# A change to a kernel

A Trainium2 kernel in raw Bass. Each change is traced through the code before it is run; then its result is given, and at the end why.

## The inputs

From the reference program:

~~~python
kernel_name = 'mk_vit_tower_d2_tok_img1024_r4_d8ce14'
~~~

The reference program's inputs, by name, type and shape:

~~~text
x: float32 [16, 3, 96, 96]
L0_tok_W_lin: float32 [256, 768]
L0_tok_b_lin: float32 [256]
L0_tok_class_token: float32 [1, 1, 256]
L0_tok_position_embeddings: float32 [1, 37, 256]
L0_attn_w_q: float32 [256, 1024]
L0_attn_w_k: float32 [256, 1024]
L0_attn_w_v: float32 [256, 1024]
L0_attn_w_o: float32 [1024, 256]
L0_attn_rel_bias_table: float32 [32, 16]
L0_ffn_router_w: float32 [7, 256]
L0_ffn_w_gate: float32 [7, 256, 1024]
L0_ffn_w_up: float32 [7, 256, 1024]
L0_ffn_w_down: float32 [7, 1024, 256]
L0_ffn_sw_gate: float32 [1, 256, 1024]
L0_ffn_sw_up: float32 [1, 256, 1024]
L0_ffn_sw_down: float32 [1, 1024, 256]
L1_attn_W_delta: float32 [256, 256]
L1_attn_b_delta: float32 [256]
L1_attn_W_value: float32 [256, 256]
L1_attn_b_value: float32 [256]
L1_ffn_W_r: float32 [256, 256]
L1_ffn_W_k: float32 [256, 256]
L1_ffn_W_v: float32 [256, 256]
L1_ffn_mu_r: float32 [256]
L1_ffn_mu_k: float32 [256]
~~~

## The kernel

This version passes the check below. Parts that the changes do not touch are left out, as marked.

~~~python
import math
from contextlib import ExitStack
import numpy as np
import concourse.bass as bass
from concourse import mybir
F32 = mybir.dt.float32
F32R = mybir.dt.float32r
ACT = mybir.ActivationFunctionType
ALU = mybir.AluOpType
AX = mybir.AxisListType
P = 128
B = 16
# ... lines 13 to 16 left out
N = B * T
D = 256
KD = D // P
# ... lines 20 to 23 left out
INNER = HEADS * DH
HP = INNER // P
HID = 1024
KH = HID // P
E = 7
NX = E + 1
C = 2
NC = N // C
# ... lines 32 to 36 left out
TT = NT // P
# ... lines 38 to 40 left out
SLOTS = 256
ST = SLOTS // P
W1 = KD * HID
# ... lines 44 to 59 left out
def pat(a, off, *dims):
    return bass.AP(a.tensor, a.offset + off, [list(a.ap[0])] + [list(d) for d in dims])
def vit_tower(nc, patches, w_lin, par, const, table, w_q, w_k, w_v, w_o, w_gate, w_up, w_down, w_l1, rconst, out):
    ctx = ExitStack()
    with ctx:
        def sb(name, cols, dt=F32):
            return ctx.enter_context(nc.sbuf_tensor(name, [P, cols], dt))
        def sem(name):
            return ctx.enter_context(nc.semaphore(name))
        ws = sb("w_stage", 3 * W1)
        vreg = sb("v_region", PAIRS * INNER)
        hT = sb("hT", KD * N)
        xnf = sb("xn_f32", KD * NT)
        xc = sb("x_centred", KD * N)
# ... lines 74 to 78 left out
        sreg = sb("s_region", 3072)
# ... lines 80 to 85 left out
        ones = sb("ones_over_d", P)
        zero = sb("zeros", P)
        small = sb("small", 24)
        wh = sb("w_hi", 3 * W1, F32R)
        wl = sb("w_lo", 3 * W1, F32R)
# ... lines 91 to 108 left out
        G = KD * SLOTS
# ... lines 110 to 133 left out
        row_f, tok_w = vreg[:, r1 + 41:r1 + 56], vreg[:, r1 + 56:r1 + 66]
        L1AT = (HID // 2, HID + HID // 2, W1 + HID // 2, W1 + HID + HID // 2)
        def last_part(i):
            if i < 4:
                return wh[:, L1AT[i]:L1AT[i] + KD * D], wl[:, L1AT[i]:L1AT[i] + KD * D]
            x_h, x_l = xg(NX)
            return x_h[:, 0:KD * D], x_l[:, 0:KD * D]
# ... lines 141 to 147 stand in the diff
        XT = [(0, 4, 7, 0), (4, 8, 7, 0), (8, 10, 6, 0)]
        assert XT[-1][1] == TT * KD
        LG0, POS0, CNT0 = 0, 48, 96
        count_i = ctx.enter_context(nc.sbuf_tensor("count_i", [P, 1], mybir.dt.int32))
        row_i = ctx.enter_context(nc.sbuf_tensor("row_i", [P, 3 * TT], mybir.dt.uint32))
        s = {n: sem(n) for n in (
            "d_par d_const d_table d_l1 d_out "
            "const_set pad_set mask_set bias_mm bias_ev d_bias tok_hi tok_lo tok_mm cls_set h_ready "
# ... lines 156 to 166 stand in the diff
        d_w = [sem(f"d_w{i}") for i in range(3)]
        w_hi = [sem(f"w_hi{i}") for i in range(3)]
        w_lo = [sem(f"w_lo{i}") for i in range(3)]
        HALVES = ("g0", "u0", "g1", "u1")
        PARTS = HALVES + ("dn",)
        d_e = {n: sem(f"d_{n}") for n in PARTS}
        hi_e = {n: sem(f"hi_{n}") for n in PARTS}
        lo_e = {n: sem(f"lo_{n}") for n in PARTS}
# ... lines 175 to 177 left out
        def bank(k, cols=512, off=0):
            return ps[:, k, off:off + cols]
        def chunk(a, c, width=N):
            return pat(a, c * NC, [width, KD], [1, NC])
        def piece(a, n, rows=KH):
            if n == "dn":
                return a[:, 2 * W1:2 * W1 + rows * D]
            return pat(a[:], (n[0] == "u") * W1 + int(n[1]) * (HID // 2), [HID, KD], [1, HID // 2])
# ... lines 186 to 189 left out
        def v_bank(pair, n):
            return 2 * (pair % 2) + n if pair < PPC else 2 + n
# ... lines 192 to 198 stand in the diff
            for i in range(3):
                for o, x, n in ((wlin_s, w_lin, KF * D // 3), (patch_s, patches, PW // 3)):
# ... lines 201 to 212 left out
            sp.dma_start(part(2).rearrange("p (k n) -> p k n", k=HP), rows(w_o, HP)).then_inc(d_w[2], 16)
# ... lines 214 to 216 left out
                sp.dma_start(pat(bias[b2 * T:(b2 + 1) * T, :], b2 * T, [T2, HEADS], [1, T]),
                             bias_q[0:T, :].rearrange("p (h k) -> p h k", h=HEADS)).then_inc(s["d_bias"], 16)
# ... lines 219 to 227 stand in the diff
                    sp.dma_start(piece(ws, n, rows).rearrange("p (k n) -> p k n", k=rows),
                                 w_down[x].rearrange("(k p) n -> p k n", p=P)[:, 0:rows, :]).then_inc(d_e[n], 16)
                else:
                    w, j = (w_gate if n[0] == "g" else w_up), int(n[1])
                    sp.dma_start(piece(ws, n),
                                 w[x].rearrange("(k p) n -> p k n", p=P)[:, :, j * (HID // 2):(j + 1) * (HID // 2)]
                                 ).then_inc(d_e[n], 16)
            def reload(n, e, rows=KH):
                sp.wait_ge(lo_e[n], e)
# ... lines 237 to 246 stand in the diff
            for n in HALVES:
                reload(n, 1)
            reload("dn", 1)
            sp.wait_ge(s["d_rows"], 16 * 2 * TT)
            sp.dma_start(x_rows[:, 0:G].rearrange("p (s n) -> p s n", s=ST),
                         xrows[0:SLOTS, :].rearrange("(s p) n -> p s n", p=P)).then_inc(s["d_x1"], 16)
            sp.dma_start(x_rows[:, G:E * G].rearrange("p (s n) -> p s n", n=D),
                         xrows[SLOTS:E * SLOTS, :].rearrange("(s p) n -> p s n", p=P)).then_inc(s["d_x2"], 16)
# ... lines 255 to 266 left out
            for c in range(C):
# ... lines 268 to 271 left out
                sp.dma_start(out.rearrange("(m p) n -> p m n", p=P)[:, :, c * NC:(c + 1) * NC],
                             chunk(tmp[5], c)).then_inc(s["d_out"], 16)
            sp.wait_ge(s["d_out"], 16 * C)
        @block.gpsimd
        def _(pool):
            g = nc.gpsimd
            g.memset(ones[:], 1.0 / D).then_inc(s["const_set"], 1)
            g.memset(zero[:], 0.0).then_inc(s["const_set"], 1)
# ... lines 280 to 283 left out
            def half_low(n, e):
                pool.wait_ge(hi_e[n], e + 1)
                g.tensor_tensor(piece(wl, n), piece(ws, n), piece(wh, n).bitcast(F32),
                                ALU.subtract).then_inc(lo_e[n], 1)
            def down_low(e, rows=KH):
                pool.wait_ge(hi_e["dn"], e + 1)
                g.tensor_tensor(piece(wl, "dn", rows), piece(ws, "dn", rows), piece(wh, "dn", rows).bitcast(F32),
                                ALU.subtract).then_inc(lo_e["dn"], 1)
            r = slice(W1 + W1 // 2, 2 * W1)
            pool.wait_ge(w_hi[1], 1)
            g.tensor_tensor(wl[:, r], ws[:, r], wh[:, r].bitcast(F32), ALU.subtract).then_inc(s["up_lo"], 1)
            for t in range(2 * HP + 1):
                if t < 2 * HP:
                    pool.wait_ge(s["maxed"], t + 1)
                    sc = pat(sreg[0:T2, :], (t % 3) * SC, [T2, 8], [1, T2])
                    g.tensor_tensor(sc, sc, pat(stat[0:T2, :], (t % 3) * 24, [1, 8], [0, T2]),
                                    ALU.subtract).then_inc(s["shifted"], 1)
                if t >= 1:
                    u = t - 1
                    pool.wait_ge(s["recip"], u + 1)
# ... lines 304 to 312 stand in the diff
                n = tokens(t)
                for k in range(2):
                    g.indirect_dma_start(xrows, bass.IndirectOffsetOnAxis(ap=row_i[0:n, k * TT + t:k * TT + t + 1], axis=0),
                                         xt_f[0:n, t * D:(t + 1) * D], None).then_inc(s["d_rows"], 16)
            half_low("u0", 1)
            half_low("u1", 1)
            down_low(1)
            pool.wait_ge(s["count_set"], 1)
            with pool.If(pool.value_load(count_i[0:1, 0:1]) <= SLOTS):
                for e in range(1, E):
                    half_low("u0", e + 1)
                    half_low("u1", e + 1)
                    down_low(e + 1)
                def fetch(t):
                    n = tokens(t)
                    for k, o in ((0, back0), (1, back1)):
# ... lines 329 to 335 stand in the diff
                    fetch(t)
                half_low("u0", NX)
                fetch(TT - 1)
                down_low(NX, KH // 2)
# ... lines 340 to 345 left out
            with pool.Else():
                def dense_expert(e):
                    def weigh(u):
                        pool.wait_ge(s["gate_mul"], e * 16 + (u + 1 - BACK))
# ... lines 350 to 353 left out
                    def low(u):
                        pool.wait_ge(s["hid_hi"], e * 16 + (u + 1 - BACK))
                        g.tensor_tensor(hid_l[:, (u % 4) * NC:(u % 4 + 1) * NC],
                                        wprod_b[:, (u % 2) * NC:(u % 2 + 1) * NC],
                                        hid_h[:, (u % 4) * NC:(u % 4 + 1) * NC].bitcast(F32),
                                        ALU.subtract).then_inc(s["hid_lo"], 1)
# ... lines 360 to 387 left out
        def _(act):
            a = nc.scalar
            def log_exp_tables():
                a.preload_act_table_set("natural_log_exp_and_others")
# ... lines 392 to 400 left out
            def preload(func, j):
                a.activation(small[:, 8 + j:9 + j], eps[:, 0:1], func)
            def square(L, c):
                act.wait_ge(s["ln_xc"], 2 * L + c + 1)
                a.activation(chunk(sq[:], c), chunk(xc[:], c), ACT.Square).then_inc(s["ln_sq"], 1)
            def root(L, c):
                r = rstd[:, c * NC:(c + 1) * NC]
                act.wait_ge(s["ln_var"], 2 * L + c + 1)
                a.activation(r, bank(var_bank(L, c), NC), ACT.Ln, bias=eps[:, 0:1]).then_inc(s["ln_log"], 1)
                act.wait_ge(s["ln_log"], 2 * L + c + 1)
                a.activation(r, r, ACT.Exp, scale=-0.5).then_inc(s["ln_rs"], 1)
            def high(L, c):
                act.wait_ge(s["ln_xn"], 2 * L + c + 1)
                a.activation(chunk(xh[:], c, NT), chunk(xnf[:], c, NT), ACT.Copy).then_inc(s["ln_hi"], 1)
# ... lines 415 to 442 left out
            def k_evac(n):
# ... lines 444 to 447 left out
                a.activation(kb[:, (hp % 2) * N + c * NC:(hp % 2) * N + (c + 1) * NC], bank(qk_bank(n) + 1, NC),
                             ACT.Copy).then_inc(s["k_ev"], 1)
# ... lines 450 to 452 left out
            for t in range(2 * HP + 2):
                if t >= 2:
# ... lines 455 to 458 left out
                    a.activation(pat(ptb[0:T2, :], (v % 2) * SC, [SC // 2, 2], [1, SC // 2]),
                                 pat(ps[0:T2, 2, :], 0, [512, 2], [1, SC // 2]), ACT.Copy).then_inc(s["pt_ev"], 1)
# ... lines 461 to 469 left out
                if t < 2 * HP:
                    act.wait_ge(s["shifted"], t + 1)
                    sc = sreg[0:T2, (t % 3) * SC:(t % 3 + 1) * SC]
                    a.activation(sc, sc, ACT.Exp).then_inc(s["expd"], 1)
                if t >= 2:
                    act.wait_ge(s["ctx_mm"], v + 1)
                    hp, c = v // 2, v % 2
                    a.activation(ctx_h[:, hp * N + c * NC:hp * N + (c + 1) * NC], bank(4 + v % 2, NC),
                                 ACT.Copy).then_inc(s["ctx_hi"], 1)
            act.dma_start(rcb, rconst).then_inc(s["d_rc"], 16)
# ... lines 480 to 497 stand in the diff
                if not (isinstance(e, int) and e == 0 and u < 2):
                    act.wait_ge(s["gate_mul"], done + (u - 1))
                a.activation(silu_b[:, (u % 2) * NC:(u % 2 + 1) * NC], bank(2 * (u % 2), NC),
                             ACT.Silu).then_inc(s["silu_ok"], 1)
            def shared_high(u):
                act.wait_ge(s["gate_mul"], u + 1)
                if u >= 4:
                    act.wait_ge(s["dn_mm"], u - 3)
                a.activation(hid_h[:, (u % 4) * NC:(u % 4 + 1) * NC], prod_b[:, (u % 2) * NC:(u % 2 + 1) * NC],
                             ACT.Copy).then_inc(s["hid_hi"], 1)
            def tokens_copy(i):
                n0, n1, b, o = XT[i]
                act.wait_ge(s["xt_mm"], i + 1)
                a.activation(xt_f[:, n0 * P:n1 * P], bank(b, (n1 - n0) * P, o), ACT.Copy).then_inc(s["xt_ok"], 1)
# ... lines 512 to 528 stand in the diff
                a.activation(xg(e)[0], src, ACT.Copy).then_inc(s["g_xh"], 1)
            rows_high(1)
            act.wait_ge(s["gu_mm"], FRONT)
            piece_high("g1", 1)
            piece_high("u1", 1)
            act.wait_ge(s["dn_mm"], FRONT)
            piece_high("dn", 1)
            def last_high():
                act.wait_ge(s["d_l1"], 16)
                for i in range(5):
                    r = slice(i * KD * D, (i + 1) * KD * D)
                    a.activation(last_part(i)[0], l1_s[:, r], ACT.Copy).then_inc(s["l1_hi"], 1)
            def back_silu(i):
                act.wait_ge(s["b_mm"], i + 1)
                a.activation(silu_k[:, (i % 2) * NC:(i % 2 + 1) * NC], bank(2 * (i % 2), NC),
                             ACT.Silu).then_inc(s["b_silu"], 1)
            def back_high(i):
                act.wait_ge(s["b_mul"], i + 1)
                a.activation(bh_h[:, i * NC:(i + 1) * NC], prod_k[:, (i % 2) * NC:(i % 2 + 1) * NC],
                             ACT.Copy).then_inc(s["b_hi"], 1)
            def scale_second(t):
                n = tokens(t)
                act.wait_ge(d_back[t], 32)
                a.activation(back1[0:n, t * D:(t + 1) * D], back1[0:n, t * D:(t + 1) * D], ACT.Copy,
                             scale=tok_w[0:n, TT + t:TT + t + 1]).then_inc(s["r_scaled"], 1)
# ... lines 554 to 562 left out
            def dense_expert(e):
                def high(u):
                    act.wait_ge(s["weighted"], e * 16 + (u - 13))
                    act.wait_ge(s["dn_mm"], e * 16 + (u - 3 - BACK))
                    a.activation(hid_h[:, (u % 4) * NC:(u % 4 + 1) * NC], wprod_b[:, (u % 2) * NC:(u % 2 + 1) * NC],
                                 ACT.Copy).then_inc(s["hid_hi"], 1)
# ... lines 569 to 574 left out
            with act.If(act.value_load(count_i[0:1, 0:1]) <= SLOTS):
                def gathered_expert(e):
                    x, final = e - 1, e == E
                    def silu(i):
                        act.wait_ge(s["g_mm"], x * 4 + (i + 1))
                        a.activation(pat(silu_g, (i % 2) * G, [SLOTS, 2], [1, SLOTS]),
                                     pat(bank(2 * (i % 2)), 0, [512, 2], [1, SLOTS]), ACT.Silu).then_inc(s["g_silu"], 1)
                    def high(i):
                        act.wait_ge(s["g_mul"], x * 4 + (i + 1))
                        a.activation(gh_h[:, i * G:(i + 1) * G], prod_g[:, (i % 2) * G:(i % 2 + 1) * G],
                                     ACT.Copy).then_inc(s["g_hi"], 1)
# ... lines 586 to 606 left out
                    o = (e % 2) * G
                    a.activation(y_s[:, o:o + D], bank(4, D), ACT.Copy).then_inc(s["y_ok"], 1)
                    act.wait_ge(s["y_ok"], 2 * e)
                    y0 = YLAST if final else x * SLOTS
# ... lines 611 to 616 stand in the diff
                for e in range(1, NX):
                    gathered_expert(e)
                back((3, 4))
            with act.Else():
                def all_high(e):
                    act.wait_ge(s["gate_mul"], e * 16 - BACK)
                    for n in HALVES:
# ... lines 624 to 629 stand in the diff
                    dense_expert(e)
                act.wait_ge(s["gate_mul"], NX * 16 - BACK)
                piece_high("g0", NX)
                piece_high("u0", NX)
                act.wait_ge(s["dn_mm"], NX * 16 - BACK)
                piece_high("dn", NX, KH // 2)
# ... lines 636 to 643 left out
            def previous(c):
                act.wait_ge(s["ln_xn"], 8 + 2 * c)
                for k in (1, 0):
                    for m in range(KD):
                        j = 2 * k + m
                        a.activation(pat(tmp[(4, 1)[k]], m * N + c * NC, [T, BC], [1, T]),
                                     pat(xnf[:], m * XW + c * BC * (T + 1), [T + 1, BC], [1, T]),
                                     ACT.Copy, scale=small[:, 4 + j:5 + j]).then_inc(s["mix_mul"], 1)
            def mix_high(c):
                for k in (1, 0):
                    act.wait_ge(s["mix_ok"], 4 * c + 4 - 2 * k)
                    a.activation(chunk((xh[:, 0:KD * N], xk_h)[k], c), chunk(tmp[2 + k], c),
                                 ACT.Copy).then_inc(s["mix_hi"], 1)
# ... lines 657 to 679 left out
        def _(dve):
            v = nc.vector
            chain = [0]
            def link(ins):
                chain[0] += 1
                ins.then_inc(s["dve_chain"], 1)
                dve.wait_ge(s["dve_chain"], chain[0])
            def sub(o, x, hi):
                return v.tensor_tensor(o, x, hi.bitcast(F32), ALU.subtract)
            def w_low(p, n):
                return sub(wl[:, p * W1:p * W1 + n], ws[:, p * W1:p * W1 + n],
                           wh[:, p * W1:p * W1 + n]).then_inc(w_lo[p], 1)
            for i in range(3):
                for j, (o, x, h, n) in enumerate(((wl, wlin_s, wh, KF * D // 3), (patch_l, patch_s, patch_h, PW // 3))):
                    r = slice(i * n, (i + 1) * n)
                    dve.wait_ge(s["tok_hi"], 2 * i + j + 1)
                    sub(o[:, r], x[:, r], h[:, r]).then_inc(s["tok_lo"], 1)
# ... lines 697 to 703 left out
            for i, (m, c) in enumerate(MC):
                dve.wait_ge(s["tok_mm"], i + 1)
                v.scalar_tensor_tensor(out=pat(hT[:], m * N + c * NC + 1, [T, BC], [1, NP]),
                                       in0=bank(4 + i, NPC).rearrange("p (b n) -> p b n", b=BC),
                                       scalar=pb[:, PB_BLIN + m:PB_BLIN + m + 1],
                                       in1=pat(pb[:], PB_POS + m * T + 1, [0, BC], [1, NP]),
# ... lines 710 to 716 stand in the diff
                v.tensor_tensor(chunk(xnf[:], c, NT), chunk(xc[:], c), pat(rstd[:], c * NC, [0, KD], [1, NC]),
                                ALU.mult).then_inc(s["ln_xn"], 1)
            def low(L, c):
                dve.wait_ge(s["ln_hi"], 2 * L + c + 1)
                sub(chunk(xl[:], c, NT), chunk(xnf[:], c, NT), chunk(xh[:], c, NT)).then_inc(s["ln_lo"], 1)
            def norm(L):
                centre(L, 0)
# ... lines 724 to 744 left out
            for t in range(2 * HP + 3):
                if t < 2 * HP:
# ... lines 747 to 751 left out
                    v.tensor_tensor(pat(sc, 0, [PPC * T2, 2], [T2, PPC], [1, T2]),
                                    pat(ps[0:T2, 0, :], 0, [512, 2], [T2, PPC], [1, T2]),
                                    pat(bias[0:T2, :], 2 * hp * T2, [T2, 2], [0, PPC], [1, T2]),
                                    ALU.add).then_inc(s["sc_ev"], 1)
                    dve.wait_ge(s["sc_ev"], t + 1)
                    v.tensor_reduce(stat[0:T2, (t % 3) * 24:(t % 3) * 24 + 8], sc.rearrange("p (g k) -> p g k", g=8),
                                    AX.X, ALU.max).then_inc(s["maxed"], 1)
# ... lines 759 to 761 left out
                if 1 <= t <= 2 * HP:
# ... lines 763 to 765 left out
                    v.tensor_reduce(sm, pat(sreg[0:T2, :], (u % 3) * SC, [T2, 8], [1, T2]),
                                    AX.X, ALU.add).then_inc(s["summed"], 1)
# ... lines 768 to 772 left out
                if t >= 3:
# ... lines 774 to 777 left out
                    sub(ctx_l[:, r], bank(4 + u % 2, NC), ctx_h[:, r]).then_inc(s["ctx_lo"], 1)
            def piece_low(n, e):
                dve.wait_ge(hi_e[n], e + 1)
                sub(piece(wl, n), piece(ws, n), piece(wh, n)).then_inc(lo_e[n], 1)
            def add_attention(i):
                m, c = MC[i]
# ... lines 784 to 809 stand in the diff
                    dve.wait_ge(s["dn_mm"], u - 3)
                r = slice((u % 4) * NC, (u % 4 + 1) * NC)
                sub(hid_l[:, r], prod_b[:, (u % 2) * NC:(u % 2 + 1) * NC], hid_h[:, r]).then_inc(s["hid_lo"], 1)
# ... lines 813 to 815 left out
            def rank_experts():
# ... lines 817 to 825 left out
                v.tensor_tensor(pat(sel_r, 0, [8, TT], [1, E]), pat(selm, 0, [E, TT], [1, E]),
                                pat(rcb, RB_REAL, [1, TT], [0, E]), ALU.mult).then_inc(s["sel_set"], 1)
            def shift_logits():
                link(v.tensor_reduce(mx5, pat(lg, 0, [8, TT], [1, E]), AX.X, ALU.max))
                v.tensor_tensor(pat(ex, 0, [E, TT], [1, E]), pat(lg, 0, [8, TT], [1, E]),
                                pat(mx5, 0, [1, TT], [0, E]), ALU.subtract).then_inc(s["rt_shift"], 1)
            def token_weights():
                dve.wait_ge(s["rt_exp"], 1)
                link(v.tensor_tensor(ex, ex, selm, ALU.mult))
                link(v.tensor_reduce(sm5, pat(ex, 0, [E, TT], [1, E]), AX.X, ALU.add))
                link(v.reciprocal(sm5, sm5))
                v.memset(pat(comb, E, [8, TT]), 1.0).then_inc(s["comb_set"], 1)
                v.tensor_tensor(pat(comb, 0, [8, TT], [1, E]), pat(ex, 0, [E, TT], [1, E]),
                                pat(sm5, 0, [1, TT], [0, E]), ALU.mult).then_inc(s["comb_set"], 1)
            def rows():
                dve.wait_ge(s["pos_mm"], 1)
# ... lines 842 to 848 left out
                v.tensor_scalar(pat(rowb, E - 1, [E, TT]), pat(rowb, E - 1, [E, TT]),
                                float(SLOTS - ZROW), None, ALU.add)
                link(v.tensor_reduce(row_f[:, 0:2 * TT], pat(pick, 0, [E, 2 * TT], [1, E]), AX.X, ALU.add))
                v.tensor_copy(row_i[:, 0:2 * TT], row_f[:, 0:2 * TT]).then_inc(s["rows_set"], 1)
                v.tensor_copy(count_i[:], count).then_inc(s["count_set"], 1)
            def late_rows():
# ... lines 855 to 868 stand in the diff
                v.tensor_tensor(hT[:, r], hT[:, r], bank(4 + i, NC), ALU.add).then_inc(done, 1)
            dve.wait_ge(s["d_const"], 16)
            for u in range(FRONT):
                r = slice((u % 2) * NC, (u % 2 + 1) * NC)
                dve.wait_ge(s["silu_ok"], u + 1)
                if u >= 2:
                    dve.wait_ge(s["hid_hi"], u - 1)
                    dve.wait_ge(s["hid_lo"], u - 1)
# ... lines 877 to 895 stand in the diff
                if u == 10:
                    dve.wait_ge(s["dn_mm"], KH)
                    add_shared(0, s["acc_ok"])
                    add_shared(1, s["acc_ok"])
            shared_low(FRONT - 1)
            def rows_low(e):
# ... lines 902 to 904 left out
                sub(pat(x_l, 0, [SLOTS, KD], [1, SLOTS]), pat(src, 0, [SLOTS, KD], [1, SLOTS]) if e == 1 else src,
                    pat(x_h, 0, [SLOTS, KD], [1, SLOTS])).then_inc(s["g_xl"], 1)
# ... lines 907 to 919 left out
            def weigh(t):
# ... lines 921 to 923 left out
                v.scalar_tensor_tensor(out=back0[0:n, o:o + D], in0=back0[0:n, o:o + D],
                                       scalar=tok_w[0:n, t:t + 1], in1=back1[0:n, o:o + D],
                                       op0=ALU.mult, op1=ALU.add).then_inc(s["mixed"], 1)
# ... lines 927 to 935 left out
            def last_low(i):
                dve.wait_ge(s["l1_hi"], i + 1)
                sub(last_part(i)[1], l1_s[:, i * KD * D:(i + 1) * KD * D], last_part(i)[0]).then_inc(s["l1_lo"], 1)
            def dense_expert(e):
                for u in range(16):
                    dve.wait_ge(s["silu_ok"], e * 16 + (u + 1 - BACK))
                    dve.wait_ge(s["weighted"], e * 16 + (u - 15))
                    r = slice((u % 2) * NC, (u % 2 + 1) * NC)
                    v.tensor_tensor(prod_b[:, r], silu_b[:, r], bank(2 * (u % 2) + 1, NC),
                                    ALU.mult).then_inc(s["gate_mul"], 1)
            with dve.If(dve.value_load(count_i[0:1, 0:1]) <= SLOTS):
                def gathered_expert(e):
                    x, final = e - 1, e == E
                    def gate(i):
                        dve.wait_ge(s["g_silu"], x * 4 + (i + 1))
                        v.tensor_tensor(pat(prod_g, (i % 2) * G, [SLOTS, 2], [1, SLOTS]),
                                        pat(silu_g, (i % 2) * G, [SLOTS, 2], [1, SLOTS]),
                                        pat(bank(2 * (i % 2)), SLOTS, [512, 2], [1, SLOTS]),
                                        ALU.mult).then_inc(s["g_mul"], 1)
                    def low(i):
                        dve.wait_ge(s["g_hi"], x * 4 + (i + 1))
                        sub(gh_l[:, i * G:(i + 1) * G], prod_g[:, (i % 2) * G:(i % 2 + 1) * G],
                            gh_h[:, i * G:(i + 1) * G]).then_inc(s["g_lo"], 1)
                    gate(0)
# ... lines 960 to 965 stand in the diff
                        rows_low(e + 1)
                    low(2)
                    gate(3)
                    low(3)
# ... lines 970 to 988 left out
                def weigh_late(t):
# ... lines 990 to 992 left out
                    v.scalar_tensor_tensor(out=back0[0:n, o:o + D], in0=back2[0:n, o:o + D],
                                           scalar=comb[0:n, t * 8 + E - 1:t * 8 + E], in1=back0[0:n, o:o + D],
                                           op0=ALU.mult, op1=ALU.add).then_inc(s["z_ok"], 1)
                def add_routed(m, c):
                    r = slice(m * N + c * NC, m * N + (c + 1) * NC)
                    v.tensor_tensor(hT[:, r], hT[:, r], pat(bank(4 - 2 * m), c * NC, [1, NC]),
                                    ALU.add).then_inc(s["h_ready"], 1)
                for c, t0, t1 in ((0, 0, 3), (1, 3, TT)):
# ... lines 1001 to 1003 left out
                    if c == 1:
                        dve.wait_ge(s["acc1_ok"], 2)
                    for m in range(KD):
                        add_routed(m, c)
            with dve.Else():
                dve.wait_ge(s["d_rows"], 16 * 2 * TT)
# ... lines 1010 to 1015 stand in the diff
                    v.tensor_copy(cbc[:, e * N:e * N + 512], bank(b)).then_inc(s["cb_ev"], 1)
                    v.tensor_copy(cbc[:, e * N + 512:(e + 1) * N], bank(b + 1, N - 512)).then_inc(s["cb_ev"], 1)
                dense_expert(1)
                with dve.Fori(2, NX) as e:
                    for n in ("g0", "g1"):
                        piece_low(n, e)
                    dve.wait_ge(hi_e["dn"], e + 1)
                    sub(piece(wl, "dn"), piece(ws, "dn"), piece(wh, "dn")).then_inc(lo_e["dn"], 1)
# ... lines 1024 to 1085 left out
            for c in range(C):
# ... lines 1087 to 1090 left out
                sub(chunk(xk_l, c), chunk(tmp[4], c), chunk(xk_h, c)).then_inc(s["k_lo"], 1)
# ... lines 1092 to 1095 left out
            for m in range(KD):
# ... lines 1097 to 1101 left out
                v.tensor_tensor(tmp[5][:, r], hT[:, r], tmp[2][:, r], ALU.add).then_inc(s["out_ok"], 1)
        @block.tensor
        def _(pe):
            mm = nc.tensor.matmul
# ... lines 1106 to 1109 left out
            for k in range(KF):
                pe.wait_ge(s["tok_lo"], 2 * (k // 2) + 2)
                for i, (m, c) in enumerate(MC):
                    w_ = slice(k * D + m * P, k * D + (m + 1) * P)
                    x_ = slice(k * NP * B + c * NPC, k * NP * B + (c + 1) * NPC)
                    w = three(bank(4 + i, NPC), wh[:, w_], wl[:, w_], patch_h[:, x_], patch_l[:, x_],
                              k == 0, k == KF - 1)
                    if k == KF - 1:
                        w.then_inc(s["tok_mm"], 1)
# ... lines 1119 to 1125 stand in the diff
                pe.wait_ge(s["ln_sq"], 2 * L + c + 1)
                for k in range(KD):
                    w = mm(bank(var_bank(L, c), NC), ones[:], sq[:, k * N + c * NC:k * N + (c + 1) * NC],
                           start=(k == 0), stop=(k == KD - 1))
                w.then_inc(s["ln_var"], 1)
# ... lines 1131 to 1180 left out
            def output(m, c, k0, k1):
                for k in range(k0, k1):
                    w_ = slice(2 * W1 + k * D + m * P, 2 * W1 + k * D + (m + 1) * P)
                    x_ = slice(k * N + c * NC, k * N + (c + 1) * NC)
                    w = three(bank(6 - 2 * c + m, NC), wh[:, w_], wl[:, w_], ctx_h[:, x_], ctx_l[:, x_],
                              k == 0, k == HP - 1)
                if k1 == HP:
                    w.then_inc(s["wo_mm"], 1)
            pe.wait_ge(s["v_ev_act"], PPC)
            pe.wait_ge(s["v_ev_dve"], PPC)
            for t in range(2 * HP + 2):
# ... lines 1192 to 1225 left out
                else:
                    m, late = t % 2, t >= 2 * HP
                    pe.wait_ge(s["q_ev"] if m == 0 else s["k_ev"], 2 * HP)
                    pe.wait_ge(w_lo[2], 2)
                    pe.wait_ge(s["ctx_lo"], 2 * HP - 3 if late else 2 * HP - 7)
                    output(m, 0, *((4, HP - 1) if late else (0, 4)))
                if t >= 2:
# ... lines 1233 to 1236 left out
                    for g in range(8):
# ... lines 1238 to 1240 left out
                        w = mm(ps[64 * hd:64 * hd + 64, 4 + u % 2, (g % 4) * T2:(g % 4 + 1) * T2],
                               v_all[0:T2, vo:vo + DH], ptb[0:T2, po:po + T2], start=True, stop=True)
                    w.then_inc(s["ctx_mm"], 1)
            pe.wait_ge(s["ctx_lo"], 2 * HP - 1)
            output(0, 0, HP - 1, HP)
            output(1, 0, HP - 1, HP)
            pe.wait_ge(s["ctx_lo"], 2 * HP)
# ... lines 1248 to 1258 stand in the diff
                if not (shared and u < 2):
                    pe.wait_ge(s["gate_mul"], u - 1 if shared else e * 16 + (u - 1 - BACK))
                for q in range(2):
                    for k in range(KD):
                        w_ = slice(q * W1 + k * HID + j * P, q * W1 + k * HID + (j + 1) * P)
                        x_ = slice(k * NT + c * NC, k * NT + (c + 1) * NC)
                        w = three(bank(2 * (u % 2) + q, NC), wh[:, w_], wl[:, w_], xh[:, x_], xl[:, x_],
                                  k == 0, k == KD - 1)
                w.then_inc(s["gu_mm"], 1)
# ... lines 1268 to 1277 left out
            def logits():
                pe.wait_ge(s["ln_lo"], 4)
                for t in range(TT):
                    for k in range(KD):
                        w = mm(bank(6, E, LG0 + t * 8), xnf[:, k * NT + t * P:k * NT + (t + 1) * P],
                               pb[:, PB_WR + k * E:PB_WR + (k + 1) * E], start=(k == 0), stop=(k == KD - 1))
                w.then_inc(s["rt_mm"], 1)
            def turn_tokens(i):
                n0, n1, b, o = XT[i]
                if i == 1:
                    pe.wait_ge(s["xt_ok"], 1)
                if i == 2:
                    pe.wait_ge(s["count_set"], 1)
                for n in range(n0, n1):
                    t, k = n // KD, n % KD
                    w = nc.tensor.transpose(bank(b, P, o + (n - n0) * P),
                                            xnf[:, k * NT + t * P:k * NT + (t + 1) * P], ident)
                w.then_inc(s["xt_mm"], 1)
            def positions():
                pe.wait_ge(s["sel_set"], 2)
# ... lines 1298 to 1302 left out
                w.then_inc(s["pos_mm"], 1)
            def turn_rows(e):
                if e == 1:
                    pe.wait_ge(s["d_x1"], 16)
                    pe.wait_ge(s["gate_mul"], FRONT - 1)
                else:
                    pe.wait_ge(s["d_x2"], 16)
                for k in range(KD):
                    for st in range(ST):
                        o = bank(0, P, k * SLOTS + st * P) if e == 1 else bank(4 + k, P, SLOTS + st * P)
                        w = nc.tensor.transpose(o, x_rows[:, (e - 1) * G + st * D + k * P:(e - 1) * G + st * D + (k + 1) * P],
                                                ident)
                w.then_inc(s["xg_mm"], 1)
            def half_ready(j, e):
                pe.wait_ge(lo_e[f"g{j}"], e + 1)
                pe.wait_ge(lo_e[f"u{j}"], e + 1)
# ... lines 1319 to 1326 stand in the diff
                if u == KH:
# ... lines 1328 to 1344 stand in the diff
                for i in range(BACK + 2):
                    if i < BACK:
                        if i >= 2:
# ... lines 1348 to 1355 left out
                    if i >= 2:
                        j = i - 2
                        if j == 0:
                            pe.wait_ge(lo_e["dn"], NX + 1)
# ... lines 1360 to 1558 left out
~~~

## The check

Each version is built for the chip and then run in the instruction-level simulator with its race detector on. The run must end, and the outputs must be finite and agree with the reference within bounds. A version can fail by a data race, a semaphore race, a deadlock, NaN or inf, wrong values, a read of memory that it has not written, or a refusal by the build. The simulator fills memory that was never written with NaN and refuses most reads of bytes that still belong to an earlier tile.

## Change 1, to the kernel above

~~~diff
--- before.py
+++ after.py
@@ -141,7 +141,8 @@
         tmp = [vreg[:, o:o + KD * N] for o in [L1W + k * KD * N for k in range(4)] + [0, KD * N]]
         silu_k, prod_k = ptb[:, 2 * NC:4 * NC], sreg[:, 4 * G:4 * G + 2 * NC]
         silu_b, prod_b, wprod_b = (sreg[:, k * 2 * NC:(k + 1) * 2 * NC] for k in range(3))
-        route = sreg[:, 1800:3072]
+        route = sreg[:, 4 * G + 2 * NC:3072]
+        ex = route[:, 0:35]
         bias_q = ptb[:, 0:HEADS * T]
         cbe = ptb[:, 0:N]
         ident = cb[:, CB_ID:CB_ID + P]
@@ -156,11 +157,11 @@
             "ln_mean ln_xc ln_sq ln_var ln_log ln_rs ln_xn ln_hi ln_lo "
             "v_mm v_ev_act v_ev_dve q_mm k_mm q_ev k_ev sc_mm sc_ev maxed shifted expd summed recip normed "
             "pt_mm pt_ev ctx_mm ctx_hi ctx_lo wo_mm "
-            "d_rc d_zero d_zero_y d_rows d_x1 d_x2 xt_mm xt_ok sel_set pos_mm count_set rows_set tokw_set acc_ok acc1_ok "
+            "d_rc d_zero d_rows d_x1 d_x2 xt_mm xt_ok sel_set pos_mm count_set rows_set acc_ok acc1_ok "
             "g_mm g_silu g_mul g_hi g_lo xg_mm g_xh g_xl g_y y_ok r_scaled mixed z_ok t_mm "
             "b_mm b_silu b_mul b_hi b_lo b_dn "
             "rt_mm rt_shift rt_exp dve_chain comb_set cb_mm cb_ev "
-            "up_lo gu_mm silu_ok gate_mul "
+            "up_lo dn0_hi dn0_lo gu_mm silu_ok gate_mul "
             "weighted cbe_set hid_hi hid_lo dn_mm moe_mm l1_hi l1_lo ra_mm ra_sig "
             "mix_mul mix_ok mix_hi mix_lo mixr_lo rk_mm r_sig k_relu k_sq k_hi k_lo vv_mm gated out_ok out0_ok").split()}
         d_patch = [sem(f"d_patch{i}") for i in range(3)]
@@ -192,7 +193,9 @@
         def qk_bank(n):
             return 4 if n == 1 else 6
         def var_bank(L, c):
-            return 6 - 2 * c if L == 1 else 4 + 2 * c
+            return 6 + c if L == 1 else 4 + 2 * c
+        def mean_bank(L, c):
+            return 7 if L == 1 and c == 1 else 2 * c
         block = ctx.enter_context(nc.Block())
         @block.sync
         def _(sp):
@@ -219,9 +222,9 @@
             sp.dma_start(xrows[0:E * SLOTS, :].rearrange("(p r) n -> p (r n)", p=P).rearrange("p (a b) -> p a b", b=P),
                          pat(zero[:], 0, [0, E * SLOTS * D // P // P], [1, P])).then_inc(s["d_zero"], 16)
             sp.dma_start(yrows[YLAST - SLOTS:YLAST, :].rearrange("(p r) n -> p (r n)", p=P).rearrange("p (a b) -> p a b", b=P),
-                         pat(zero[:], 0, [0, SLOTS * D // P // P], [1, P])).then_inc(s["d_zero_y"], 16)
+                         pat(zero[:], 0, [0, SLOTS * D // P // P], [1, P])).then_inc(s["d_zero"], 16)
             sp.dma_start(yrows[ZROW:ZROW + P, :].rearrange("p (a b) -> p a b", b=P),
-                         pat(zero[:], 0, [0, D // P], [1, P])).then_inc(s["d_zero_y"], 16)
+                         pat(zero[:], 0, [0, D // P], [1, P])).then_inc(s["d_zero"], 16)
             def load(n, e, rows=KH):
                 x = e % NX
                 if n == "dn":
@@ -237,10 +240,10 @@
                 load(n, e, rows)
             sp.wait_ge(w_lo[0], 1)
             load("g0", 0)
-            load("g1", 0)
             sp.wait_ge(w_lo[1], 1)
             sp.wait_ge(s["up_lo"], 1)
             load("u0", 0)
+            load("g1", 0)
             load("u1", 0)
             sp.wait_ge(w_lo[2], 2)
             load("dn", 0)
@@ -304,9 +307,10 @@
                     sc = pat(sreg[0:T2, :], (u % 3) * SC, [T2, 8], [1, T2])
                     g.tensor_tensor(sc, sc, pat(stat[0:T2, :], (u % 3) * 24 + 16, [1, 8], [0, T2]),
                                     ALU.mult).then_inc(s["normed"], 1)
+            half_low("u0", 0)
+            pool.wait_ge(s["ln_lo"], 3)
             half_low("u1", 0)
-            down_low(0)
-            pool.wait_ge(s["d_zero"], 16)
+            pool.wait_ge(s["d_zero"], 48)
             pool.wait_ge(s["rows_set"], 1)
             for t in range(TT):
                 pool.wait_ge(s["xt_ok"], (1, 1, 2, 2, 3)[t])
@@ -329,7 +333,6 @@
                         g.indirect_dma_start(o[0:n, t * D:(t + 1) * D], None, yrows[0:YLAST, :],
                                              bass.IndirectOffsetOnAxis(ap=row_i[0:n, k * TT + t:k * TT + t + 1], axis=0)
                                              ).then_inc(d_back[t], 16)
-                pool.wait_ge(s["d_zero_y"], 32)
                 pool.wait_ge(d_y[0], 16 * (E // 2))
                 pool.wait_ge(d_y[1], 16 * (E // 2))
                 for t in range(TT - 1):
@@ -480,18 +483,21 @@
             def piece_high(n, e, rows=KH):
                 act.wait_ge(d_e[n], e * 16 + 16)
                 a.activation(piece(wh, n, rows), piece(ws, n, rows), ACT.Copy).then_inc(hi_e[n], 1)
+            def shared_down_high(i, done):
+                h = slice(2 * W1 + i * W1 // 2, 2 * W1 + (i + 1) * W1 // 2)
+                act.wait_ge(d_e["dn"], 16)
+                a.activation(wh[:, h], ws[:, h], ACT.Copy).then_inc(done, 1)
             piece_high("g0", 0)
+            piece_high("u0", 0)
+            square(1, 0)
             piece_high("g1", 0)
-            square(1, 0)
-            piece_high("u0", 0)
+            root(1, 0)
             piece_high("u1", 0)
-            root(1, 0)
+            high(1, 0)
+            preload(ACT.Silu, 7)
             act.wait_ge(s["wo_mm"], 4)
-            piece_high("dn", 0)
-            high(1, 0)
+            shared_down_high(0, s["dn0_hi"])
             square(1, 1)
-            root(1, 1)
-            preload(ACT.Silu, 7)
             def silu(e, u):
                 done = 0 if isinstance(e, int) and e == 0 else e * 16 - BACK
                 act.wait_ge(s["gu_mm"], done + (u + 1))
@@ -512,17 +518,23 @@
             for u in range(FRONT):
                 silu(0, u)
                 if u == 0:
+                    shared_high(0)
+                    log_exp_tables()
+                    root(1, 1)
+                    preload(ACT.Silu, 7)
+                if u == 1:
                     high(1, 1)
-                if u >= 1:
+                    shared_down_high(1, hi_e["dn"])
+                if u >= 2:
                     shared_high(u - 1)
-                if u in (2, 3, 5):
-                    tokens_copy((2, 3, 5).index(u))
-                if u == 6:
-                    act.wait_ge(s["rt_shift"], 1)
-                    a.activation(route[:, 80:115], route[:, 80:115], ACT.Exp).then_inc(s["rt_exp"], 1)
+                if u in (3, 4, 6):
+                    tokens_copy((3, 4, 6).index(u))
                 if u in (7, 8):
                     piece_high(("g0", "u0")[u - 7], 1)
             shared_high(FRONT - 1)
+            def weight_exponentials():
+                act.wait_ge(s["rt_shift"], 1)
+                a.activation(ex, ex, ACT.Exp).then_inc(s["rt_exp"], 1)
             def rows_high(e):
                 act.wait_ge(s["xg_mm"], e)
                 src = bank(0) if e == 1 else pat(bank(4), SLOTS, [512, KD], [1, SLOTS])
@@ -611,6 +623,8 @@
                     act.dma_start(yrows[y0:y0 + SLOTS, :].rearrange("(s p) n -> p s n", p=P),
                                   y_s[:, o:o + G].rearrange("p (s n) -> p s n", s=ST)).then_inc(d_y[e % 2], 16)
                     piece_high("dn", e + 1, KH // 2 if final else KH)
+                    if e == 1:
+                        weight_exponentials()
                     if final:
                         for t in range(3):
                             scale_second(t)
@@ -624,6 +638,7 @@
                         piece_high(n, e)
                     act.wait_ge(s["dn_mm"], e * 16 - BACK)
                     piece_high("dn", e)
+                weight_exponentials()
                 dense_expert(1)
                 with act.Fori(2, NX) as e:
                     all_high(e)
@@ -710,7 +725,7 @@
                                        op0=ALU.add, op1=ALU.add).then_inc(s["h_ready"], 1)
             def centre(L, c):
                 dve.wait_ge(s["ln_mean"], 2 * L + c + 1)
-                v.tensor_tensor(chunk(xc[:], c), chunk(hT[:], c), pat(bank(2 * c), 0, [0, KD], [1, NC]),
+                v.tensor_tensor(chunk(xc[:], c), chunk(hT[:], c), pat(bank(mean_bank(L, c)), 0, [0, KD], [1, NC]),
                                 ALU.subtract).then_inc(s["ln_xc"], 1)
             def normal(L, c):
                 dve.wait_ge(s["ln_rs"], 2 * L + c + 1)
@@ -784,26 +799,29 @@
                 r = slice(m * N + c * NC, m * N + (c + 1) * NC)
                 dve.wait_ge(s["wo_mm"], i + 1)
                 v.tensor_tensor(hT[:, r], hT[:, r], bank(6 - 2 * c + m, NC), ALU.add).then_inc(s["h_ready"], 1)
+            def shared_down_low(i, ready, done):
+                h = slice(2 * W1 + i * W1 // 2, 2 * W1 + (i + 1) * W1 // 2)
+                dve.wait_ge(ready, 1)
+                sub(wl[:, h], ws[:, h], wh[:, h]).then_inc(done, 1)
             add_attention(0)
             add_attention(1)
+            piece_low("g0", 0)
             centre(1, 0)
-            piece_low("g0", 0)
+            add_attention(2)
             piece_low("g1", 0)
-            piece_low("u0", 0)
-            add_attention(2)
+            normal(1, 0)
+            low(1, 0)
             add_attention(3)
-            normal(1, 0)
             centre(1, 1)
-            low(1, 0)
             dve.wait_ge(s["d_rc"], 16)
             v.tensor_copy(tri_r, rcb[:, RB_TRI:RB_TRI + P])
             v.tensor_copy(one_r, rcb[:, RB_ONES:RB_ONES + P])
             v.memset(sel_r.bitcast(F32), 0.0).then_inc(s["sel_set"], 1)
             dve.wait_ge(s["sel_set"], 1)
-            normal(1, 1)
-            lg, gt, eq = route[:, 0:40], route[:, 120:365], route[:, 365:610]
-            rank, selm, mx5, sm5 = route[:, 610:645], route[:, 645:680], route[:, 680:685], route[:, 685:690]
-            ex, rowb, pick = route[:, 80:115], route[:, 690:725], route[:, 725:795]
+            shared_down_low(0, s["dn0_hi"], s["dn0_lo"])
+            gt, eq = sreg[:, 1800:2045], sreg[:, 2045:2290]
+            rank, selm, mx5, sm5 = route[:, 40:75], route[:, 75:110], route[:, 110:115], route[:, 115:120]
+            rowb, pick, lg = route[:, 120:155], route[:, 155:225], route[:, 225:265]
             def shared_low(u):
                 dve.wait_ge(s["hid_hi"], u + 1)
                 if u >= 4:
@@ -855,14 +873,14 @@
                 o = row_f[:, 2 * TT:3 * TT]
                 link(v.tensor_tensor(o, pat(rowb, E - 1, [E, TT]), pat(selm, E - 1, [E, TT]), ALU.mult))
                 link(v.tensor_scalar(o, o, float(ZROW), None, ALU.add))
-                v.tensor_copy(row_i[:, 2 * TT:3 * TT], o).then_inc(s["tokw_set"], 1)
+                v.tensor_copy(row_i[:, 2 * TT:3 * TT], o)
             def choice_weights():
                 for k in range(2):
                     w = v.scalar_tensor_tensor(out=pat(pick, k * 35, [E, TT], [1, E]), in0=pat(rank, 0, [E, TT], [1, E]),
                                                scalar=float(k), in1=pat(comb, 0, [8, TT], [1, E]),
                                                op0=ALU.is_equal, op1=ALU.mult)
                 link(w)
-                v.tensor_reduce(tok_w, pat(pick, 0, [E, 2 * TT], [1, E]), AX.X, ALU.add).then_inc(s["tokw_set"], 1)
+                v.tensor_reduce(tok_w, pat(pick, 0, [E, 2 * TT], [1, E]), AX.X, ALU.add)
             def add_shared(i, done):
                 m, c = MC[i]
                 r = slice(m * N + c * NC, m * N + (c + 1) * NC)
@@ -877,19 +895,20 @@
                 v.tensor_tensor(prod_b[:, r], silu_b[:, r], bank(2 * (u % 2) + 1, NC),
                                 ALU.mult).then_inc(s["gate_mul"], 1)
                 if u == 0:
+                    shared_low(0)
+                    normal(1, 1)
+                if u == 1:
                     low(1, 1)
-                if u >= 1:
+                if u >= 2:
                     shared_low(u - 1)
-                if u == 1:
+                if u == 2:
                     rank_experts()
                     shift_logits()
                 if u == 3:
+                    shared_down_low(1, hi_e["dn"], lo_e["dn"])
+                if u == 4:
                     rows()
-                if u == 7:
-                    token_weights()
                 if u == 9:
-                    dve.wait_ge(s["comb_set"], 2)
-                    choice_weights()
                     late_rows()
                 if u == 8:
                     piece_low("g0", 1)
@@ -960,6 +979,10 @@
                     low(0)
                     gate(1)
                     low(1)
+                    if e == 2:
+                        token_weights()
+                        dve.wait_ge(s["comb_set"], 2)
+                        choice_weights()
                     piece_low("g0", e + 1)
                     gate(2)
                     if not final:
@@ -1010,6 +1033,7 @@
                 dve.wait_ge(s["d_x1"], 16)
                 dve.wait_ge(s["d_x2"], 16)
                 dve.wait_ge(s["xg_mm"], 1)
+                token_weights()
                 for e in range(E):
                     dve.wait_ge(s["cb_mm"], e + 1)
                     b = 2 * (e % 2)
@@ -1119,7 +1143,7 @@
             def mean(L, c):
                 pe.wait_ge(s["h_ready"], 4 * L + 2 * c + 2)
                 for k in range(KD):
-                    w = mm(bank(2 * c, NC), ones[:], hT[:, k * N + c * NC:k * N + (c + 1) * NC],
+                    w = mm(bank(mean_bank(L, c), NC), ones[:], hT[:, k * N + c * NC:k * N + (c + 1) * NC],
                            start=(k == 0), stop=(k == KD - 1))
                 w.then_inc(s["ln_mean"], 1)
             def variance(L, c):
@@ -1248,11 +1272,9 @@
             output(0, 1, 0, HP // 2)
             mean(1, 0)
             output(0, 1, HP // 2, HP)
-            output(1, 1, 0, HP // 2)
+            output(1, 1, 0, 1)
             variance(1, 0)
-            output(1, 1, HP // 2, HP)
-            mean(1, 1)
-            variance(1, 1)
+            output(1, 1, 1, HP)
             def gate_up(e, u):
                 shared = isinstance(e, int) and e == 0
                 c, j = unit(u) if shared else (u // KH, u % KH)
@@ -1319,8 +1341,9 @@
             half_ready(0, 0)
             pe.wait_ge(s["ln_lo"], 3)
             gate_up(0, 0)
+            mean(1, 1)
             gate_up(0, 1)
-            logits()
+            variance(1, 1)
             for u in range(2, FRONT):
                 if u == KH // 2:
                     half_ready(1, 0)
@@ -1328,17 +1351,21 @@
                     pe.wait_ge(s["ln_lo"], 4)
                 gate_up(0, u)
                 if u == 2:
+                    pe.wait_ge(s["dn0_lo"], 1)
+                if u == 6:
                     pe.wait_ge(lo_e["dn"], 1)
                 if u == KH + 2:
                     pe.wait_ge(s["xt_ok"], 3)
                     pe.wait_ge(s["count_set"], 1)
-                if u == 3:
+                if u == 4:
                     positions()
                 if u == FRONT - 1:
                     turn_rows(1)
                 down(0, u - 2, first=u - 2 in (0, KH))
-                if u in (2, 3, 5):
-                    turn_tokens((2, 3, 5).index(u))
+                if u == 2:
+                    logits()
+                if u in (3, 4, 6):
+                    turn_tokens((3, 4, 6).index(u))
             down(0, FRONT - 2)
             down(0, FRONT - 1)
             def back():
~~~

### Trace

**Step 1. Hunks in order.**
- `route` becomes `sreg[4G+2NC:3072]`, and `ex` is its columns 0:35.
- Names `d_zero_y` and `tokw_set` go; `dn0_hi` and `dn0_lo` come.
- `var_bank(1,c)` becomes 6, 7; the new `mean_bank` gives 0, 7 for layer 1.
- SP: the `yrows` zeroing counts on `d_zero`; `load("g1",0)` moves later.
- Pool: gains `half_low("u0",0)`, loses `down_low(0)`, waits `ln_lo` 3 and `d_zero` 48; the `d_zero_y` wait goes.
- ACT: the shared down weights are rounded in two halves; `root(1,1)` moves into the FRONT loop and `high(1,1)` from u=0 to u=1 in it; the token copies shift one unit; the weight `Exp` moves into the branches.
- DVE: new order of centre, normal and low; `shared_down_low`; router scratch moves; `token_weights` and `choice_weights` move to expert 2, or `token_weights` alone in Else.
- PE: `mean(1,1)` and `variance(1,1)` go between gate_ups; logits, positions and turns shift later; `dn0_lo` is waited at u=2 and `lo_e["dn"]` at u=6.

**Step 2. Scratch columns.** G = 2·256 = 512, so 4G = 2048 and 2NC = N. N lies between 513 and 640, from TT = 5 and the `N - 512` slice. The line defining T is left out, so N = 640 is the worst case: `route` then starts at 2688 and has 384 columns. The highest use is `lg` at 225:265, which fits. `prod_k` ends exactly where `route` starts. `rank` 40:75, `selm` 75:110, `mx5` 110:115, `sm5` 115:120, `rowb` 120:155 and `pick` 155:225 are disjoint. `gt` and `eq` occupy 1800:2290, in part under `prod_k`, but serve ranking at u=2, long before the back stage writes `prod_k`. Three slices of 2NC for `silu_b`, `prod_b`, `wprod_b` end at 3N; N > 600 would overlap 1800 even in the version that passes. `comb` is defined in left-out lines. `row_f` starting at `r1 + 41` fits `comb` (40 columns) plus `count` standing before it in `vreg`; no clash is shown.

**Step 3. `d_zero`.** Three DMAs add 16 each, and Pool waits 48, the full sum. No intermediate value is used by a printed line, so the skill's warning on shared DMA semaphores (DMA: a partial count does not say whose bytes landed) does not bite. The later fetch follows this wait on Pool, which covers both `yrows` zeroings.

**Step 4. First pieces.** ACT now runs g0, u0, square(1,0), g1, root(1,0), u1, high(1,0). DVE runs add 0, add 1, g0 low, centre(1,0), add 2, g1 low, normal(1,0), low(1,0), add 3, centre(1,1). PE runs mean(1,0), output(0,1), one k of output(1,1), variance(1,0), then the rest.
Can these block? centre(1,0) needs mean(1,0), which needs `h_ready` 6, given by adds 0 and 1. square(1,0) gives `ln_sq` 3; variance gives `ln_var` 3; g1 high precedes root, and `piece_low("g1",0)` needs only that. add 2 needs `wo_mm` 3, issued before variance. There is no cycle.
`high(1,0)` no longer follows `wo_mm` 4. It writes `xh`, while output still reads `ctx_h` and `ctx_l`. `xh` fed q and k for late head pairs while early contexts were already stored, so they cannot share bytes.

**Step 5. Down halves.** W1 = 2·1024 = 2048, so each half is 1024 columns, four rows of D = 256. Half 0 is written after `wo_mm` 4, so the `w_o` values there are dead. DVE waits `dn0_hi` 1, then increments `dn0_lo`. Half 1 uses `hi_e["dn"]` and `lo_e["dn"]`, one increment each, so later counts `e + 1` still match. PE first uses row 0 at u=2 behind `dn0_lo`, and row 4 at u=6 behind `lo_e["dn"]` 1. `reload("dn",1)` waits `lo_e["dn"]` 1; the half 0 subtraction is earlier in the strict FIFO of VectorE, with intervening self-waits passed.

**Step 6. FRONT loop, u=0 and 1.** PE: gate_up(0,0) to banks 0, 1; mean(1,1) to 7; gate_up(0,1) to 2, 3; variance(1,1) to 7. mean waits `h_ready` 8, so add 1, the reader of bank 7, is done. variance waits `ln_sq` 4, which follows `ln_xc` 4, so centre(1,1) has read bank 7. gate_up(0,0) waits `ln_lo` 3, after centre(1,0) read bank 0.
ACT: square(1,1) needs `ln_xc` 4, reached since mean(1,1) follows only gate_up(0,0). silu(0,0), shared_high(0) at `gate_mul` 1, root(1,1) at `ln_var` 4. DVE: gate, shared_low(0), normal(1,1) at `ln_rs` 4. At u=1 ACT high(1,1) gives `ln_hi` 4 and DVE low(1,1) gives `ln_lo` 4. No cycle.
Two `preload(ACT.Silu, 7)` calls write `small[:,15]`. Between them ACT waits `gate_mul` 1, which needs `silu_ok` 1 from an ACTIVATE after the first preload on a strict FIFO engine, so they are ordered.

**Step 7. Middle trips.** u=2: PE down(0,0) to banks 4, 5, whose adds ended before `h_ready` 8; then logits to bank 6 after `ln_lo` 4. DVE does shared_low(1) before ranking, so down(0,1) is not starved. u=3: tokens group 0 goes to bank 7; `ln_lo` 4 implies root(1,1) has read it. u=4: `half_ready(1,0)` needs Pool's u1 low; Pool needs `ln_lo` 3 and ACT's u0 and u1 high. positions waits `sel_set` 2, from DVE u=2; turn 1 waits `xt_ok` 1, from ACT u=3. DVE rows gives `count_set`. u=6: turn 2 overwrites bank 6 after `count_set`. u=10: `xt_ok` 3 guards banks 6 and 7 before down(0,8). u=15: `turn_rows(1)` is unchanged. Slots of `prod_b` stay guarded by `hid_hi` and `hid_lo` u-1.

**Step 8. Late weights, gathered branch.** ACT runs `Exp` at the end of expert 1. DVE waits `rt_exp` at expert 2 after low(1), which needs `g_hi` 6 from ACT's expert 2; no cycle. `ex`, `rank` and `selm` sit above `prod_k` and survive. `tok_w` is read by ACT's scale_second behind `d_back`, which follows `d_y` for expert 6, hence DVE products later than `choice_weights`. The third `row_i` slice, written at u=9, precedes `gate_mul` values that ACT's later pieces depend on. Were waits on `tokw_set` removed? None appear in the diff, and a surviving one would fail by name; none is printed.

**Step 9. `link` across branches.** `chain[0]` counts at build time. The gathered body emits three links from `token_weights` and one from `choice_weights`. The Else body is traced next, so its first link waits four above what an Else run has incremented. If Else runs, DVE hangs there. Does it run? About 2·N/7, under 185 rows per expert, against SLOTS = 256: usual inputs take the gathered branch. A later link after the branches would hang as well, since the builder count is three ahead; none is printed, and lines 1024 to 1085 are left out.

**Step 10. Weighing.** The main path shows no unordered access or cycle. The riskiest new access is bank 7 shared by mean(1,1) and variance(1,1), closed by `pe.wait_ge(s["ln_sq"], 2 * L + c + 1)`. The chain miscount is real but bites only on the dense branch, or on an unseen later link. The forecast is a pass, with a hang as the main alternative.

Verdict before the run: it passes the check (chance of passing: 74 in 100).

### Result

The version deadlocked.

~~~text
DeadlockException: Deadlock detected!
simulate(): machine quiescent with 55 timeline(s) still parked — deadlock:
  core 0 I-1558: parked on SemWait { wait: SyncWait { sync_type: semaphore, id: 117, ant_name: Some("ln_xc"), wait_mode: sem_ge_imm, wait_value: Some(5), wait_reg: None }, receive_overhead_ns: 8 }
  core 0 I-164: parked on SemWait { wait: SyncWait { sync_type: semaphore, id: 216, ant_name: Some("out0_ok"), wait_mode: sem_ge_imm, wait_value: Some(1), wait_reg: None }, receive_overhead_ns: 0 }
  core 0 I-2525: parked on SemWait { wait: SyncWait { sync_type: semaphore, id: 182, ant_name: Some("dve_chain"), wait_mode: sem_ge_imm, wait_value: Some(22), wait_reg: None }, receive_overhead_ns: 11 }
[cut]
~~~

## Trying a fix

Step 9 found this: only a DVE `link` waits on `dve_chain`. The waiter on `ln_xc` 5 is layer 2's square, so ACT left its branch; 22 is likely a link past the DVE branches, three too high. The message is cut. Both branches must enter and leave with equal counts.

~~~diff
--- before.py
+++ after.py
@@ -880,5 +880,6 @@
                                                scalar=float(k), in1=pat(comb, 0, [8, TT], [1, E]),
                                                op0=ALU.is_equal, op1=ALU.mult)
-                link(w)
+                w.then_inc(s["comb_set"], 1)
+                dve.wait_ge(s["comb_set"], 3)
                 v.tensor_reduce(tok_w, pat(pick, 0, [E, 2 * TT], [1, E]), AX.X, ALU.add)
             def add_shared(i, done):
@@ -1034,4 +1035,5 @@
                 dve.wait_ge(s["d_x2"], 16)
                 dve.wait_ge(s["xg_mm"], 1)
+                chain[0] -= 3
                 token_weights()
                 for e in range(E):
~~~

Each branch now adds three links, and Else starts from the count the gathered branch started from, so a later link waits for what really ran. The fourth link moves to `comb_set` 3, whose increment follows the DVE wait for 2. The risks are an unseen user of `comb_set` and an ordering fault in the moved weights, `tok_w` above all, that the deadlock hid. The count itself closes, so a pass is more likely than not. Chance of passing: 77 in 100.

The patched version passed the check.

The run confirms that the program ends with correct outputs, which bears out the balanced count; the patched version was not run on a chip. It cures the fault and gives up no overlap or part of the change: the wait for `comb_set` 3 replaces a link. The link past the branches stands in left-out lines. Its place follows from the message: ACT has left its branch, and a link in the gathered body is emitted before Else, so it waits for no increment that only Else makes. `chain[0] -= 3` restores the count exactly only if the left-out lines of the gathered body emit no further link; if they do, an Else run would still hang. That the Else path ran is not shown.

## Why change 1 failed

The deciding rule, from the code, is that a build-time count must equal the increments executed on the path taken. Before the change the links of `token_weights()` and `choice_weights()` stood under `if u == 7:` and `if u == 9:`, ahead of the branches, where both counts agree. A chip would hang too (not run): the Trainium skill's page on debugging hangs names unsatisfiable semaphore waits as a cause.

The trace in hindsight. Step 9 found the miscount and both its effects, including that "A later link after the branches would hang as well". It then set that effect aside with "none is printed", and step 10 weighed it as a side risk. The assumption left unchecked was that the gathered path was safe. The print gave reason to doubt it: `link` is a general same-engine wait of DVE, the counter leaves the branches three ahead of a gathered run, and a long stretch of further DVE code follows, much of it left out.

Step 8 called the late weights free of a cycle, which holds for `rt_exp` but did not ask about the links moved with them. The numbers four and three in step 9 are right. Step 7 puts `turn_rows(1)` at u=15, but the code has `if u == FRONT - 1:`, and counts such as `NX * 16 - BACK` for `gate_mul` make FRONT 16 minus BACK, hence less than 16; the failure does not turn on this. Step 4's claim that `xh` and the context buffers "cannot share bytes" rests on inference, not on a printed address. In the patched version the printed links no longer miscount.

To carry over. When instructions whose waits come from a build-time counter are moved into an If/Else, compare the count after both emitted bodies with the increments of each single path. Restore the counter at Else, and where a wait from the counter can follow the branches, see that the exit count matches the increments of every path; a mismatch there weighs against a pass even on the usual path.
